# A change to a kernel

A Trainium2 kernel in raw Bass. Each change is traced through the code before it is run; then its result is given, and at the end why.

## The reference

~~~python
import numpy as np
import jax
import jax.numpy as jnp
def _softmax(x, axis=-1):
    return jax.nn.softmax(x, axis=axis)
def _gelu(x):
    return jax.nn.gelu(x, approximate=True)
def _silu(x):
    return jax.nn.silu(x)
def _sigmoid(x):
    return jax.nn.sigmoid(x)
def _layernorm(x, axis=-1, eps=1e-05):
    m = jnp.mean(x, axis=axis, keepdims=True)
    v = jnp.var(x, axis=axis, keepdims=True)
    return (x - m) / jnp.sqrt(v + eps)
def _scatter_add(tgt, idx, src, axis=0):
    return tgt.at[idx].add(src)
def _segment_sum(src, seg, n):
    return jax.ops.segment_sum(src, seg, n)
kernel_name = 'mk_adj_preln_d1_adj_r2_3937d6'
def setup_inputs(seed: int=0):
    np.random.seed(seed)
    _w = jnp.asarray
    def _rec_inputs():
        import jax
        import jax.numpy as jnp
        _gk = jax.random.key(seed)
        x = 7.22e-05 + 1 * jax.random.normal(jax.random.fold_in(_gk, 1), (8, 2048, 128), jnp.float32)
        _a = jax.random.bernoulli(jax.random.fold_in(_gk, 2), 0.000976562, (2048, 2048))
        _a = jnp.logical_or(_a, jnp.swapaxes(_a, -1, -2))
        _a = jnp.logical_or(_a, jnp.eye(2048, dtype=bool))
        _af = _a.astype(jnp.float32)
        _af = _af * jax.random.uniform(jax.random.fold_in(_gk, 3), (2048, 2048), jnp.float32, 0.05, 0.119748)
        adj = _af
        return (x, adj)
    x, adj = _rec_inputs()
    def _L0_gnn_setup():
        import jax, jax.numpy as jnp
        import numpy as np
        B, N, F_IN, F_OUT = (8, 2048, 128, 128)
        key = jax.random.key(seed)
        k1, k2, k3 = jax.random.split(key, 3)
        H = jax.random.normal(k1, (B, N, F_IN), dtype=jnp.float32)
        W = jax.random.normal(k2, (F_IN, F_OUT), dtype=jnp.float32) * (1.0 / np.sqrt(F_IN))
        A = jax.random.normal(k3, (N, N), dtype=jnp.float32) * (1.414 * np.sqrt(2.0 / (N + N)))
        return {'H': H, 'W': W, 'A': A}
    _L0_gnn_all = _L0_gnn_setup()
    _L0_gnn_in = {k: v for k, v in _L0_gnn_all.items() if k in ('W',)}
    del _L0_gnn_all
    return {'x': x, 'adj': adj, 'L0_gnn_W': _L0_gnn_in['W']}
def reference(x, adj, L0_gnn_W):
    import jax
    import jax.numpy as jnp
    def _L0_gnn_ref(H, W, A):
        import jax, jax.numpy as jnp
        import numpy as np
        B, N, F_IN, F_OUT = (8, 2048, 128, 128)
        HW = jnp.einsum('bnf,fo->bno', H, W)
        A_norm = jax.nn.relu((A + A.T) * 0.5)
        D = jnp.sum(A_norm, axis=1)
        D_safe = jnp.where(D > 0, D, 1.0)
        d_inv_sqrt = jnp.where(D > 0, D_safe ** (-0.5), 0.0)
        DAD = d_inv_sqrt[:, None] * A_norm * d_inv_sqrt[None, :]
        L_norm = jnp.eye(N, dtype=H.dtype) - DAD
        out = jnp.einsum('nm,bmo->bno', L_norm, HW)
        return jax.nn.relu(out)
    h = jnp.maximum(_layernorm(x, axis=-1), 0.0)
    x = x + _L0_gnn_ref(h, L0_gnn_W, adj)
    return x
_drawn_inputs = setup_inputs
def setup_inputs(seed=0):
    import zlib
    import numpy as np
    out = dict(_drawn_inputs(seed))
    spreads = {}
    factors = {}
    for name, (base, spread) in spreads.items():
        noise = np.random.default_rng([zlib.crc32(name.encode()), seed]).standard_normal(out[name].shape)
        drawn = base * np.exp(spread * noise) if base else spread * noise
        out[name] = jnp.asarray(drawn.astype(out[name].dtype))
    for name, factor in factors.items():
        out[name] = (out[name] * factor).astype(out[name].dtype)
    return out
~~~

## The kernel

This version passes the check below.

~~~python
from contextlib import ExitStack
import concourse.bass as bass
from concourse import mybir
from concourse.alu_op_type import AluOpType as ALU
F32 = mybir.dt.float32
F16 = mybir.dt.float16
U32 = mybir.dt.uint32
ACT = mybir.ActivationFunctionType
AX_X = mybir.AxisListType.X
P = 128
GRP = 4
WIDE = GRP * P
EPS = 1e-5
H_SCALE = 2.0 ** 10
W_SCALE = 2.0 ** 10
G_SCALE = 2.0 ** -18
DVE_MIRRORS = (3,)
LN_BATCH = 2
LN_SLOTS = 4
LN_OPS = 7
SPARES = 2
LEAD = 2
ACCS = 6
XN = 2
SUMS = 3
H_EARLY = 1
H_LEAD = 3
def gnn_layer(nc, x, adj, w, out):
    B, N, F = x.shape
    T = N // P
    G = T // GRP
    HALVES = B // GRP
    STAGES = HALVES * G
    TILES = STAGES * GRP
    STEPS = G * T
    assert (HALVES, F, w.shape[1]) == (2, P, P)
    steps = [(i, j) for j in range(G) for i in range(j + 1)]
    pairs = [s for s, (i, j) in enumerate(steps) if i < j]
    done = {}
    for s in range(len(steps)):
        left = [p for p in pairs if p < s and p not in done]
        done |= {p: s for p in left}
    mirrors_at = {s: [p for p in pairs if done[p] == s] for s in range(len(steps))}
    FRONT = len(steps)
    x_step = [1, 1, 2, 2, 3, 3, 4, 4, 5, 5, 6, 6, 7, 7, 9, 9]
    stat_slot = [s + 1 - FRONT for s in x_step[:14]] + [0, 0]
    h_slot = [max(0, u - H_LEAD) if u >= H_EARLY else -1 for u in range(T)]
    h_slot += [12 + 3 * k for k in range(T)]
    stat_slot += [h_slot[T + k - k % LN_BATCH] - 5 + k % LN_BATCH for k in range(T)]
    h_at, stat_at = {}, {}
    for u in range(HALVES * T):
        h_at.setdefault(h_slot[u], []).append(u)
        stat_at.setdefault(stat_slot[u], []).append(u)
    assert [u for slot in sorted(h_at) for u in h_at[slot]] == list(range(HALVES * T))
    assert [u for slot in sorted(stat_at) for u in stat_at[slot]] == list(range(HALVES * T))
    x_v = x.rearrange("(h b) (t p) f -> h t p b f", b=GRP, p=P)
    x_rows = x.rearrange("b (g i p) f -> b g p i f", i=GRP, p=P)
    out_rows = out.rearrange("b (g i p) f -> b g p i f", i=GRP, p=P)
    adj_v = adj.rearrange("(i k p) m -> i p k m", k=GRP, p=P)
    with ExitStack() as ctx:
        def sb(name, shape, dt=F32):
            return ctx.enter_context(nc.sbuf_tensor(name, shape, dt))
        def sem(name):
            return ctx.enter_context(nc.semaphore(name))
        S = sb("S", [P, T, N])
        L16 = S[:].bitcast(F16)
        hbuf = sb("hbuf", [P, HALVES * T, 2, WIDE], F16)
        spare = sb("spare", [P, SPARES, WIDE], F16)
        xn = sb("xn", [P, XN, WIDE])
        g16 = sb("g16", [P, 2, 2, WIDE], F16)
        res = sb("res", [P, 2, WIDE])
        sums = sb("sums", [P, SUMS, WIDE])
        dsv = sb("dsv", [P, 2, WIDE])
        ident = sb("ident", [P, P])
        w16 = sb("w16", [P, 2, P], F16)
        svec = sb("svec", [P, P])
        stats = sb("stats", [P, 2, GRP, 6])
        mv = sb("mv", [P, LN_SLOTS, GRP, 2])
        lnt = sb("lnt", [P, 2, 4, LN_BATCH * GRP])
        mhalf = sb("mhalf", [P, LN_BATCH * GRP])
        dsafe = sb("dsafe", [P, T])
        dpos = sb("dpos", [P, T])
        dneg = sb("dneg", [P, T])
        dminus = sb("dminus", [P, T])
        gmax = sb("gmax", [P, 4])
        ones, w_abs, w_raw, w_inv = (res[:, 0, i * P:(i + 1) * P] for i in range(4))
        w_sum, w_sb = (res[:, 1, i * P:(i + 1) * P] for i in range(2))
        deg = xn[:, 0, 0:4 * T].rearrange("p (i t) -> p i t", i=4)
        deg_part = xn[:, 1, 0:T * G].rearrange("p (t c) -> p t c", t=T)
        ps = ctx.enter_context(nc.psum_tensor("ps", [P, 8, WIDE], F32))
        def x_buf(u, b0=0, b1=GRP):
            home = hbuf[:, u + T if u < T else u].rearrange("p c w -> p (c w)").bitcast(F32)
            return home[:, b0 * P:b1 * P]
        def xn_buf(u, b0=0, b1=GRP):
            return x_buf(u, b0, b1) if u < T else xn[:, u % XN, b0 * P:b1 * P]
        def l_hi(t):
            if t < SPARES:
                return spare[:, t, :]
            g, mt = (t - SPARES) // T, (t - SPARES) % T
            return L16[:, mt, (2 * g + 1) * WIDE:(2 * g + 2) * WIDE]
        def l_lo(t):
            return L16[:, t % T, 2 * (t // T) * WIDE:(2 * (t // T) + 1) * WIDE]
        def s_piece(t):
            return S[:, t % T, (t // T) * WIDE:(t // T + 1) * WIDE]
        adj_in = [[sem(f"adj_in{i}_{j}") for j in range(G)] for i in range(G)]
        w_in = sem("w_in")
        x_in = [sem(f"x_in{u}") for u in range(T)]
        x2_in = [sem(f"x2_in{s}") for s in range(4)]
        sums_in = [sem(f"sums_in{s}") for s in range(SUMS)]
        out_done = [sem(f"out_done{s}") for s in range(SUMS)]
        ident_zero = sem("ident_zero")
        ident_ready = sem("ident_ready")
        w_chain = sem("w_chain")
        w_summed = sem("w_summed")
        a_turned = sem("a_turned")
        a_added = sem("a_added")
        s_ready = sem("s_ready")
        m_turned = sem("m_turned")
        m_taken_act = sem("m_taken_act")
        m_taken_dve = sem("m_taken_dve")
        deg_chain = sem("deg_chain")
        deg_safe = sem("deg_safe")
        deg_root = sem("deg_root")
        max_ready = sem("max_ready")
        max_turned = sem("max_turned")
        d_ready = sem("d_ready")
        stats_raw = sem("stats_raw")
        stats_ready = sem("stats_ready")
        ln_chain = sem("ln_chain")
        xn_ready = sem("xn_ready")
        h_hi_ready = sem("h_hi_ready")
        h_lo_ready = sem("h_lo_ready")
        s_diag = sem("s_diag")
        l_hi_ready = sem("l_hi_ready")
        l_lo_ready = sem("l_lo_ready")
        acc_done = sem("acc_done")
        g_hi_ready = sem("g_hi_ready")
        g_lo_ready = sem("g_lo_ready")
        prod_done = sem("prod_done")
        prod_taken = sem("prod_taken")
        dsv_ready = sem("dsv_ready")
        sum_ready = sem("sum_ready")
        def wait_x(eng, u):
            if u < T:
                eng.wait_ge(x_in[u], 16)
            else:
                eng.wait_ge(x2_in[u % 4], 16 * ((u - T) // 4 + 1))
        block = ctx.enter_context(nc.Block())
        @block.sync
        def _(sp):
            def load_x(u):
                done = x_in[u] if u < T else x2_in[u % 4]
                sp.dma_start(x_buf(u).rearrange("p (b f) -> p b f", b=GRP), x_v[u // T, u % T]).then_inc(done, 16)
            def load_sums(e):
                s, b = e // GRP, e % GRP
                sp.dma_start(sums[:, e % SUMS, :].rearrange("p (i f) -> p i f", i=GRP),
                             x_rows[GRP * (s // G) + b, s % G]).then_inc(sums_in[e % SUMS], 16)
            def store_sums(e):
                s, b = e // GRP, e % GRP
                sp.wait_ge(sum_ready, e + 1)
                sp.dma_start(out_rows[GRP * (s // G) + b, s % G],
                             sums[:, e % SUMS, :].rearrange("p (i f) -> p i f", i=GRP)).then_inc(out_done[e % SUMS], 16)
            def load_adj(i, j):
                sp.dma_start(S[:, GRP * i:GRP * (i + 1), j * WIDE:(j + 1) * WIDE],
                             adj_v[i][:, :, j * WIDE:(j + 1) * WIDE]).then_inc(adj_in[i][j], 16)
            sp.dma_start(w_raw, w).then_inc(w_in, 16)
            for s, (i, j) in enumerate(steps):
                load_adj(i, j)
                if i < j:
                    load_adj(j, i)
                for u in range(T):
                    if x_step[u] == s:
                        load_x(u)
            for e in range(SUMS):
                load_sums(e)
            for k in range(T):
                sp.wait_ge(h_hi_ready, k + 1)
                sp.wait_ge(h_lo_ready, k + 1)
                if k >= 4:
                    sp.wait_ge(x2_in[k % 4], 16 * (k // 4))
                load_x(T + k)
            for e in range(TILES):
                store_sums(e)
                if e + SUMS < TILES:
                    sp.wait_ge(out_done[e % SUMS], 16 * (e // SUMS + 1))
                    load_sums(e + SUMS)
            for s in range(SUMS):
                sp.wait_ge(out_done[s], 16 * ((TILES - 1 - s) // SUMS + 1))
        @block.gpsimd
        def _(pool):
            nc.gpsimd.memset(ident[:], 0.0).then_inc(ident_zero, 1)
            nc.gpsimd.memset(mhalf[:], -0.5).then_inc(ident_zero, 1)
            pool.wait_ge(ident_zero, 2)
            nc.gpsimd.affine_select(out=ident[:], in_=ident[:], compare_op=ALU.not_equal, fill=1.0, base=0,
                                    pattern=[[-1, P]], channel_multiplier=1).then_inc(ident_ready, 1)
            def normalise(first):
                k = first // LN_BATCH
                slot = first % LN_SLOTS
                neg_mean, v, y, t = (lnt[:, k % 2, i, :] for i in range(4))
                mean, var = (mv[:, slot:slot + LN_BATCH, :, i].rearrange("p u b -> p (u b)") for i in range(2))
                at = LN_OPS * k
                pool.wait_ge(stats_ready, first + LN_BATCH)
                nc.gpsimd.tensor_scalar(v, var, 1.0, EPS, ALU.mult, ALU.add).then_inc(ln_chain, 1)
                nc.gpsimd.tensor_scalar(neg_mean, mean, -1.0, 0.0, ALU.mult, ALU.add).then_inc(ln_chain, 1)
                pool.wait_ge(ln_chain, at + 1)
                nc.gpsimd.tensor_tensor(y, v, mhalf[:], ALU.pow).then_inc(ln_chain, 1)
                pool.wait_ge(ln_chain, at + 3)
                nc.gpsimd.tensor_tensor(t, v, y, ALU.mult).then_inc(ln_chain, 1)
                pool.wait_ge(ln_chain, at + 4)
                nc.gpsimd.tensor_tensor(t, t, y, ALU.mult).then_inc(ln_chain, 1)
                pool.wait_ge(ln_chain, at + 5)
                nc.gpsimd.tensor_scalar(t, t, -0.5 * H_SCALE, 1.5 * H_SCALE, ALU.mult, ALU.add).then_inc(ln_chain, 1)
                pool.wait_ge(ln_chain, at + 6)
                nc.gpsimd.tensor_tensor(y, y, t, ALU.mult).then_inc(ln_chain, 1)
                pool.wait_ge(ln_chain, at + 7)
                for u in range(first, first + LN_BATCH):
                    if u >= T + XN:
                        pool.wait_ge(h_lo_ready, u - XN + 1)
                    for b in range(GRP):
                        c = (u - first) * GRP + b
                        last = nc.gpsimd.tensor_scalar(xn_buf(u, b, b + 1), x_buf(u, b, b + 1), neg_mean[:, c:c + 1],
                                                       y[:, c:c + 1], ALU.add, ALU.mult)
                    last.then_inc(xn_ready, 1)
            def scale_rows(s):
                if s >= 2:
                    pool.wait_ge(prod_taken, GRP * (s - 1))
                g = s % G
                nc.gpsimd.tensor_tensor(
                    dsv[:, s % 2, :].rearrange("p (i f) -> p i f", i=GRP),
                    svec[:].unsqueeze(1).to_broadcast([P, GRP, P]),
                    dpos[:, GRP * g:GRP * (g + 1)].unsqueeze(2).to_broadcast([P, GRP, P]),
                    ALU.mult).then_inc(dsv_ready, 1)
            def add_x(e):
                pool.wait_ge(prod_taken, e + 1)
                pool.wait_ge(sums_in[e % SUMS], 16 * (e // SUMS + 1))
                nc.gpsimd.tensor_tensor(sums[:, e % SUMS, :], res[:, e % 2, :], sums[:, e % SUMS, :],
                                        ALU.add).then_inc(sum_ready, 1)
            for u in range(0, T, LN_BATCH):
                normalise(u)
            pool.wait_ge(d_ready, 2)
            for s in range(2):
                scale_rows(s)
            for tau in range(STEPS):
                for u in stat_at.get(tau - 1, []):
                    if u > T and u % LN_BATCH == LN_BATCH - 1:
                        normalise(u - LN_BATCH + 1)
                s = tau // T
                if s and 1 <= tau % T <= GRP:
                    add_x(GRP * (s - 1) + tau % T - 1)
                    if tau % T == GRP:
                        scale_rows(s + 1)
            for e in range(GRP * (G - 1), TILES):
                add_x(e)
                if e % GRP == GRP - 1 and G < e // GRP + 2 < STAGES:
                    scale_rows(e // GRP + 2)
        @block.scalar
        def _(act):
            act.wait_ge(ident_ready, 1)
            nc.scalar.activation(gmax[:, 3:4], ident[:, 0:1], ACT.Sqrt)
            def relu_s(s, k):
                i, j = steps[s]
                n = GRP * j + k
                act.wait_ge(a_added, GRP * s + k + 1)
                piece = S[:, n, i * WIDE:(i + 1) * WIDE]
                nc.scalar.activation(piece, piece, ACT.Relu, accum_out=deg_part[:, n, i:i + 1]).then_inc(s_ready, 1)
            def take_mirror(s, k):
                i, j = steps[s]
                r = GRP * i + k
                act.wait_ge(m_turned, GRP * pairs.index(s) + k + 1)
                nc.scalar.activation(S[:, r, j * WIDE:(j + 1) * WIDE], ps[:, 4 + k, :], ACT.Copy,
                                     accum_out=deg_part[:, r, j:j + 1]).then_inc(m_taken_act, 1)
            def split_h_hi(u):
                act.wait_ge(xn_ready, u + 1)
                nc.scalar.activation(hbuf[:, u, 0, :], xn_buf(u), ACT.Relu).then_inc(h_hi_ready, 1)
            def split_l_hi(t):
                if t >= SPARES:
                    act.wait_ge(l_lo_ready, t - SPARES + 1)
                g, mt = t // T, t % T
                if mt // GRP == g:
                    act.wait_ge(s_diag, mt + 1)
                nc.scalar.activation(l_hi(t), s_piece(t), ACT.Copy, scale=dneg[:, mt:mt + 1]).then_inc(l_hi_ready, 1)
            def split_g_hi(e):
                act.wait_ge(acc_done, e + 1)
                if e >= 2:
                    act.wait_ge(prod_done, e - 1)
                nc.scalar.activation(g16[:, e % 2, 0, :], ps[:, e % ACCS, :], ACT.Copy,
                                     scale=G_SCALE).then_inc(g_hi_ready, 1)
            for s in range(len(steps)):
                for k in range(GRP):
                    relu_s(s, k)
                    for p in mirrors_at[s]:
                        if k not in DVE_MIRRORS:
                            take_mirror(p, k)
                for u in h_at.get(s - FRONT, []):
                    split_h_hi(u)
            act.wait_ge(deg_safe, 1)
            nc.scalar.activation(deg[:, 1, :], dsafe[:], ACT.Sqrt).then_inc(deg_root, 1)
            act.wait_ge(d_ready, 1)
            for t in range(LEAD):
                split_l_hi(t)
            for tau in range(STEPS):
                s = tau // T
                if s and tau % T < GRP:
                    split_g_hi(GRP * (s - 1) + tau % T)
                if tau + LEAD < STEPS:
                    split_l_hi(tau + LEAD)
                for u in h_at.get(tau, []):
                    split_h_hi(u)
            for e in range(GRP * (G - 1), TILES):
                split_g_hi(e)
        @block.vector
        def _(dve):
            def statistics(u):
                wait_x(dve, u)
                if u >= LN_SLOTS:
                    dve.wait_ge(xn_ready, u - LN_SLOTS + 1)
                for b in range(GRP):
                    nc.vector.bn_stats(stats[:, u % 2, b, :], x_buf(u, b, b + 1)).then_inc(stats_raw, 1)
                for b in range(GRP):
                    dve.wait_ge(stats_raw, GRP * u + b + 1)
                    last = nc.vector.bn_aggr(mv[:, u % LN_SLOTS, b, :], stats[:, u % 2, b, :])
                last.then_inc(stats_ready, 1)
            def split_h_lo(u):
                dve.wait_ge(h_hi_ready, u + 1)
                nc.vector.scalar_tensor_tensor(hbuf[:, u, 1, :], xn_buf(u), 0.0, hbuf[:, u, 0, :], ALU.max,
                                               ALU.subtract).then_inc(h_lo_ready, 1)
            def add_transposed(s, k):
                i, j = steps[s]
                dve.wait_ge(a_turned, GRP * s + (k + 1 if i < j else GRP))
                piece = S[:, GRP * j + k, i * WIDE:(i + 1) * WIDE]
                nc.vector.tensor_tensor(piece, ps[:, k, :], piece, ALU.add).then_inc(a_added, 1)
            def take_mirror(s, k):
                i, j = steps[s]
                r = GRP * i + k
                dve.wait_ge(m_turned, GRP * pairs.index(s) + k + 1)
                nc.vector.tensor_scalar(S[:, r, j * WIDE:(j + 1) * WIDE], ps[:, 4 + k, :], 0.0, None, ALU.max, ALU.add,
                                        accum_out=deg_part[:, r, j:j + 1]).then_inc(m_taken_dve, 1)
            def take_diag(mt):
                d = S[:, mt, mt * P:(mt + 1) * P]
                nc.vector.scalar_tensor_tensor(d, ident[:], dminus[:, mt:mt + 1], d, ALU.mult, ALU.add).then_inc(s_diag, 1)
            def split_l_lo(t):
                dve.wait_ge(l_hi_ready, t + 1)
                nc.vector.scalar_tensor_tensor(l_lo(t), s_piece(t), dneg[:, t % T:t % T + 1], l_hi(t), ALU.mult,
                                               ALU.subtract).then_inc(l_lo_ready, 1)
            def split_g_lo(e):
                dve.wait_ge(g_hi_ready, e + 1)
                nc.vector.scalar_tensor_tensor(g16[:, e % 2, 1, :], ps[:, e % ACCS, :], G_SCALE, g16[:, e % 2, 0, :],
                                               ALU.mult, ALU.subtract).then_inc(g_lo_ready, 1)
            def take_product(e):
                dve.wait_ge(prod_done, e + 1)
                dve.wait_ge(dsv_ready, e // GRP + 1)
                if e >= 2:
                    dve.wait_ge(sum_ready, e - 1)
                nc.vector.scalar_tensor_tensor(res[:, e % 2, :], ps[:, 6 + e % 2, :], 0.0, dsv[:, e // GRP % 2, :],
                                               ALU.max, ALU.mult).then_inc(prod_taken, 1)
            nc.vector.memset(ones, 1.0).then_inc(w_chain, 1)
            dve.wait_ge(w_in, 16)
            nc.vector.scalar_tensor_tensor(w_abs, w_raw, -1.0, w_raw, ALU.mult, ALU.max).then_inc(w_chain, 1)
            dve.wait_ge(w_summed, 1)
            nc.vector.tensor_scalar(w_sum, ps[:, 6, 0:P], 1e-30, None, ALU.max).then_inc(w_chain, 1)
            dve.wait_ge(w_chain, 3)
            nc.vector.tensor_scalar(w_sum.bitcast(U32), w_sum.bitcast(U32), 0x7F800000, None,
                                    ALU.bitwise_and).then_inc(w_chain, 1)
            dve.wait_ge(w_chain, 4)
            nc.vector.reciprocal(w_inv, w_sum).then_inc(w_chain, 1)
            nc.vector.tensor_scalar(svec[:], w_sum, 1.0 / (H_SCALE * W_SCALE * G_SCALE), None, ALU.mult)
            dve.wait_ge(w_chain, 5)
            nc.vector.scalar_tensor_tensor(w_sb, w_raw, W_SCALE, w_inv, ALU.mult, ALU.mult).then_inc(w_chain, 1)
            dve.wait_ge(w_chain, 6)
            nc.vector.tensor_copy(w16[:, 0, :], w_sb).then_inc(w_chain, 1)
            dve.wait_ge(w_chain, 7)
            nc.vector.tensor_tensor(w16[:, 1, :], w_sb, w16[:, 0, :], ALU.subtract).then_inc(w_chain, 1)
            for s in range(len(steps)):
                for k in range(GRP):
                    add_transposed(s, k)
                for p in mirrors_at[s]:
                    for k in DVE_MIRRORS:
                        take_mirror(p, k)
                for u in stat_at.get(s - FRONT, []):
                    statistics(u)
                for u in h_at.get(s - FRONT, []):
                    split_h_lo(u)
            D, root, y, t = (deg[:, i, :] for i in range(4))
            top, scale, unscale = (gmax[:, i:i + 1] for i in range(3))
            dve.wait_ge(s_ready, GRP * len(steps))
            dve.wait_ge(m_taken_act, (GRP - len(DVE_MIRRORS)) * len(pairs))
            dve.wait_ge(m_taken_dve, len(DVE_MIRRORS) * len(pairs))
            nc.vector.reduce_sum(D, deg_part, AX_X).then_inc(deg_chain, 1)
            dve.wait_ge(deg_chain, 1)
            nc.vector.scalar_tensor_tensor(dsafe[:], D, 0.0, D, ALU.is_le, ALU.add).then_inc(deg_safe, 1)
            dve.wait_ge(deg_safe, 1)
            nc.vector.reduce_max(top, dsafe[:], AX_X).then_inc(max_ready, 1)
            nc.vector.tensor_scalar(dminus[:], dsafe[:], -1.0, None, ALU.mult).then_inc(deg_chain, 1)
            dve.wait_ge(deg_chain, 2)
            take_diag(0)
            dve.wait_ge(max_turned, 1)
            nc.vector.reduce_max(top, ps[:, 4, 0:P], AX_X).then_inc(deg_chain, 1)
            dve.wait_ge(deg_root, 1)
            nc.vector.reciprocal(y, root).then_inc(deg_chain, 1)
            dve.wait_ge(deg_chain, 3)
            nc.vector.tensor_scalar(unscale.bitcast(U32), top.bitcast(U32), 1, 0x7F800000, ALU.logical_shift_right,
                                    ALU.bitwise_and).then_inc(deg_chain, 1)
            dve.wait_ge(deg_chain, 4)
            nc.vector.tensor_tensor(t, dsafe[:], y, ALU.mult).then_inc(deg_chain, 1)
            dve.wait_ge(deg_chain, 5)
            nc.vector.reciprocal(scale, unscale).then_inc(deg_chain, 1)
            dve.wait_ge(deg_chain, 6)
            nc.vector.tensor_tensor(t, t, y, ALU.mult).then_inc(deg_chain, 1)
            dve.wait_ge(deg_chain, 8)
            nc.vector.tensor_scalar(t, t, -0.5, 1.5, ALU.mult, ALU.add).then_inc(deg_chain, 1)
            dve.wait_ge(deg_chain, 9)
            nc.vector.tensor_tensor(y, y, t, ALU.mult).then_inc(deg_chain, 1)
            dve.wait_ge(deg_chain, 10)
            nc.vector.tensor_scalar(dneg[:], y, scale, -2.0 ** (13 - 64), ALU.mult, ALU.mult).then_inc(d_ready, 1)
            nc.vector.tensor_scalar(dpos[:], y, unscale, 2.0 ** (64 - 13), ALU.mult, ALU.mult).then_inc(d_ready, 1)
            dve.wait_ge(d_ready, 1)
            for tau in range(STEPS):
                s = tau // T
                if tau == 0:
                    for t in range(LEAD):
                        take_diag(t + 1)
                        split_l_lo(t)
                if s and tau % T < GRP:
                    split_g_lo(GRP * (s - 1) + tau % T)
                if tau + LEAD < STEPS:
                    split_l_lo(tau + LEAD)
                if s and 1 <= tau % T <= GRP:
                    take_product(GRP * (s - 1) + tau % T - 1)
                for u in h_at.get(tau, []):
                    split_h_lo(u)
                if tau < T - LEAD - 1:
                    take_diag(tau + LEAD + 1)
                for u in stat_at.get(tau, []):
                    statistics(u)
            for e in range(GRP * (G - 1), TILES):
                split_g_lo(e)
                take_product(e)
        @block.tensor
        def _(pe):
            pe.wait_ge(w_chain, 2)
            nc.tensor.matmul(ps[:, 6, 0:P], ones, w_abs, start=True, stop=True).then_inc(w_summed, 1)
            pe.wait_ge(ident_ready, 1)
            def turn_adj(s, k):
                i, j = steps[s]
                n = GRP * j + k
                if s:
                    pe.wait_ge(a_added, GRP * (s - 1) + k + 1)
                for q in range(GRP):
                    last = nc.tensor.transpose(ps[:, k, q * P:(q + 1) * P], S[:, GRP * i + q, n * P:(n + 1) * P], ident[:])
                last.then_inc(a_turned, 1)
            def turn_mirror(s, k):
                i, j = steps[s]
                r, p = GRP * i + k, pairs.index(s)
                if p:
                    if k in DVE_MIRRORS:
                        pe.wait_ge(m_taken_dve, len(DVE_MIRRORS) * (p - 1) + DVE_MIRRORS.index(k) + 1)
                    else:
                        by_act = [q for q in range(GRP) if q not in DVE_MIRRORS]
                        pe.wait_ge(m_taken_act, len(by_act) * (p - 1) + by_act.index(k) + 1)
                for q in range(GRP):
                    last = nc.tensor.transpose(ps[:, 4 + k, q * P:(q + 1) * P], S[:, GRP * j + q, r * P:(r + 1) * P], ident[:])
                last.then_inc(m_turned, 1)
            for s, (i, j) in enumerate(steps):
                pe.wait_ge(adj_in[i][j], 16)
                if i < j:
                    pe.wait_ge(adj_in[j][i], 16)
                for k in range(GRP):
                    turn_adj(s, k)
                for p in mirrors_at[s]:
                    pe.wait_ge(s_ready, GRP * (p + 1))
                    for k in range(GRP):
                        turn_mirror(p, k)
            pe.wait_ge(max_ready, 1)
            nc.tensor.transpose(ps[:, 4, 0:P], gmax[:, 0:1].to_broadcast([P, P]), ident[:]).then_inc(max_turned, 1)
            def products(s, mt, blocks):
                half, g = s // G, s % G
                u, t = half * T + mt, g * T + mt
                for b in blocks:
                    e = GRP * s + b
                    if mt == 0 and e >= ACCS:
                        pe.wait_ge(g_lo_ready, e - ACCS + 1)
                    acc, cols = ps[:, e % ACCS, :], slice(b * P, (b + 1) * P)
                    nc.tensor.matmul(acc, hbuf[:, u, 0, cols], l_hi(t), start=(mt == 0), stop=False)
                    nc.tensor.matmul(acc, hbuf[:, u, 0, cols], l_lo(t), start=False, stop=False)
                    last = nc.tensor.matmul(acc, hbuf[:, u, 1, cols], l_hi(t), start=False, stop=(mt == T - 1))
                    if mt == T - 1:
                        last.then_inc(acc_done, 1)
            def multiply_w(e):
                pe.wait_ge(g_lo_ready, e + 1)
                if e == 0:
                    pe.wait_ge(w_chain, 8)
                if e >= 2:
                    pe.wait_ge(prod_taken, e - 1)
                for i in range(GRP):
                    acc, cols = ps[:, 6 + e % 2, i * P:(i + 1) * P], slice(i * P, (i + 1) * P)
                    nc.tensor.matmul(acc, g16[:, e % 2, 0, cols], w16[:, 0, :], start=True, stop=False)
                    nc.tensor.matmul(acc, g16[:, e % 2, 0, cols], w16[:, 1, :], start=False, stop=False)
                    last = nc.tensor.matmul(acc, g16[:, e % 2, 1, cols], w16[:, 0, :], start=False, stop=True)
                last.then_inc(prod_done, 1)
            for s in range(G):
                for mt in range(T - 2):
                    pe.wait_ge(l_lo_ready, s * T + mt + 1)
                    if s == 0:
                        pe.wait_ge(h_lo_ready, mt + 1)
                    if s and mt < 2:
                        products(s, mt, (0, 1))
                        if mt == 1:
                            multiply_w(GRP * (s - 1))
                            products(s, 0, (2, 3))
                            products(s, 1, (2, 3))
                            multiply_w(GRP * (s - 1) + 1)
                    else:
                        products(s, mt, range(GRP))
                        if s and mt < GRP:
                            multiply_w(GRP * (s - 1) + mt)
                pe.wait_ge(l_lo_ready, (s + 1) * T)
                if s == 0:
                    pe.wait_ge(h_lo_ready, T)
                for b in range(GRP):
                    products(s, T - 2, [b])
                    products(s, T - 1, [b])
            pe.wait_ge(h_lo_ready, HALVES * T)
            for s in range(G, STAGES):
                for b in range(GRP):
                    for mt in range(T):
                        products(s, mt, [b])
                        if s == G and b < 2 and mt % 6 == 5:
                            multiply_w(GRP * (G - 1) + 2 * b + mt // 6)
                        if (s > G or b == 3) and mt == 5:
                            multiply_w(GRP * s + b - 1)
                        if s == G and b == 2 and mt in (5, 11):
                            multiply_w(GRP * s + mt // 6)
            multiply_w(TILES - 1)
_INS = ["x", "adj", "L0_gnn_W"]
def kernel(**inputs):
    import numpy as _np
    import concourse.bacc as _bacc
    from concourse import mybir as _mybir
    from concourse.bass_utils import run_bass_kernel_spmd as _run
    nc = _bacc.Bacc("TRN2", target_bir_lowering=False, num_devices=1, dynamic_dma_scratch_size=1024)
    arrays, args = {}, []
    for name in _INS:
        a = _np.ascontiguousarray(inputs[name])
        arrays[f"in_{name}_dram"] = a
        args.append(nc.dram_tensor(f"in_{name}_dram", a.shape, _mybir.dt.from_np(a.dtype), kind="ExternalInput").ap())
    x = arrays["in_x_dram"]
    out = nc.dram_tensor("out_0_dram", x.shape, _mybir.dt.from_np(x.dtype), kind="ExternalOutput").ap()
    gnn_layer(nc, *args, out)
    r = _run(nc, [arrays], core_ids=[0])
    return r.results[0]["out_0_dram"]
~~~

## The check

Each version is built for the chip and then run in the instruction-level simulator with its race detector on. The run must end, and the outputs must be finite and agree with the reference within bounds. A version can fail by a data race, a semaphore race, a deadlock, NaN or inf, wrong values, a read of memory that it has not written, or a refusal by the build. The simulator fills memory that was never written with NaN and refuses most reads of bytes that still belong to an earlier tile. The race detector takes semaphore waits and drains, with what follows from them, as order. Queue order serves between TensorE's matmuls and transposes, except in the row-tile case below; on another engine it does not order a compute instruction's write after an earlier compute instruction's read, whatever the distance. It also counts as data races, when nothing orders them, two engines on one PSUM bank and 32-partition quadrant, reads included; two matmuls from different row tiles of one tiling mode into one bank and quadrant; and two Pool instructions in which different Q7 cores both read or both write the same 16 partitions, the cores being counted from each operand's start partition. A wait on an engine's compute instruction covers its earlier compute instructions. Most reads of SBUF or PSUM bytes last written under another tensor's name are refused, padding included.

## Change 1, to the kernel above

~~~diff
--- before.py
+++ after.py
@@ -19,21 +19,22 @@
 LN_SLOTS = 4
 LN_OPS = 7
 SPARES = 2
-LEAD = 2
+LEAD = 6
+PAIR = 2
+W_AT = (3, 5)
 ACCS = 6
 XN = 2
 SUMS = 3
-H_EARLY = 1
-H_LEAD = 3
 def gnn_layer(nc, x, adj, w, out):
     B, N, F = x.shape
     T = N // P
     G = T // GRP
-    HALVES = B // GRP
-    STAGES = HALVES * G
-    TILES = STAGES * GRP
+    QUARTERS = B // PAIR
+    UNITS = T // PAIR
+    STAGES = QUARTERS * G
+    TILES = STAGES * PAIR
     STEPS = G * T
-    assert (HALVES, F, w.shape[1]) == (2, P, P)
+    assert (QUARTERS, F, w.shape[1]) == (4, P, P)
     steps = [(i, j) for j in range(G) for i in range(j + 1)]
     pairs = [s for s, (i, j) in enumerate(steps) if i < j]
     done = {}
@@ -42,18 +43,18 @@
         done |= {p: s for p in left}
     mirrors_at = {s: [p for p in pairs if done[p] == s] for s in range(len(steps))}
     FRONT = len(steps)
-    x_step = [1, 1, 2, 2, 3, 3, 4, 4, 5, 5, 6, 6, 7, 7, 9, 9]
-    stat_slot = [s + 1 - FRONT for s in x_step[:14]] + [0, 0]
-    h_slot = [max(0, u - H_LEAD) if u >= H_EARLY else -1 for u in range(T)]
-    h_slot += [12 + 3 * k for k in range(T)]
-    stat_slot += [h_slot[T + k - k % LN_BATCH] - 5 + k % LN_BATCH for k in range(T)]
+    x_step = [1, 2, 3, 4, 5, 6, 9, 9]
+    stat_slot = [s + 1 - FRONT for s in x_step[:6]] + [0, 0]
+    h_slot = [-2, -1, 0, 0, 0, 2, 4, 6]
+    h_slot += [16 + 6 * k for k in range(UNITS)] + [68 + 6 * k for k in range(2 * UNITS)]
+    stat_slot += [h_slot[UNITS + k - k % LN_BATCH] - 8 + k % LN_BATCH for k in range(3 * UNITS)]
     h_at, stat_at = {}, {}
-    for u in range(HALVES * T):
+    for u in range(QUARTERS * UNITS):
         h_at.setdefault(h_slot[u], []).append(u)
         stat_at.setdefault(stat_slot[u], []).append(u)
-    assert [u for slot in sorted(h_at) for u in h_at[slot]] == list(range(HALVES * T))
-    assert [u for slot in sorted(stat_at) for u in stat_at[slot]] == list(range(HALVES * T))
-    x_v = x.rearrange("(h b) (t p) f -> h t p b f", b=GRP, p=P)
+    assert [u for slot in sorted(h_at) for u in h_at[slot]] == list(range(QUARTERS * UNITS))
+    assert [u for slot in sorted(stat_at) for u in stat_at[slot]] == list(range(QUARTERS * UNITS))
+    x_v = x.rearrange("(h b) (u i p) f -> h u i p b f", b=PAIR, i=PAIR, p=P)
     x_rows = x.rearrange("b (g i p) f -> b g p i f", i=GRP, p=P)
     out_rows = out.rearrange("b (g i p) f -> b g p i f", i=GRP, p=P)
     adj_v = adj.rearrange("(i k p) m -> i p k m", k=GRP, p=P)
@@ -64,7 +65,7 @@
             return ctx.enter_context(nc.semaphore(name))
         S = sb("S", [P, T, N])
         L16 = S[:].bitcast(F16)
-        hbuf = sb("hbuf", [P, HALVES * T, 2, WIDE], F16)
+        hbuf = sb("hbuf", [P, QUARTERS * UNITS, 2, WIDE], F16)
         spare = sb("spare", [P, SPARES, WIDE], F16)
         xn = sb("xn", [P, XN, WIDE])
         g16 = sb("g16", [P, 2, 2, WIDE], F16)
@@ -89,10 +90,10 @@
         deg_part = xn[:, 1, 0:T * G].rearrange("p (t c) -> p t c", t=T)
         ps = ctx.enter_context(nc.psum_tensor("ps", [P, 8, WIDE], F32))
         def x_buf(u, b0=0, b1=GRP):
-            home = hbuf[:, u + T if u < T else u].rearrange("p c w -> p (c w)").bitcast(F32)
+            home = hbuf[:, u + 2 * UNITS if u < 2 * UNITS else u].rearrange("p c w -> p (c w)").bitcast(F32)
             return home[:, b0 * P:b1 * P]
         def xn_buf(u, b0=0, b1=GRP):
-            return x_buf(u, b0, b1) if u < T else xn[:, u % XN, b0 * P:b1 * P]
+            return x_buf(u, b0, b1) if u < 2 * UNITS else xn[:, u % XN, b0 * P:b1 * P]
         def l_hi(t):
             if t < SPARES:
                 return spare[:, t, :]
@@ -104,7 +105,7 @@
             return S[:, t % T, (t // T) * WIDE:(t // T + 1) * WIDE]
         adj_in = [[sem(f"adj_in{i}_{j}") for j in range(G)] for i in range(G)]
         w_in = sem("w_in")
-        x_in = [sem(f"x_in{u}") for u in range(T)]
+        x_in = [sem(f"x_in{u}") for u in range(2 * UNITS)]
         x2_in = [sem(f"x2_in{s}") for s in range(4)]
         sums_in = [sem(f"sums_in{s}") for s in range(SUMS)]
         out_done = [sem(f"out_done{s}") for s in range(SUMS)]
@@ -141,24 +142,26 @@
         dsv_ready = sem("dsv_ready")
         sum_ready = sem("sum_ready")
         def wait_x(eng, u):
-            if u < T:
-                eng.wait_ge(x_in[u], 16)
+            if u < 2 * UNITS:
+                eng.wait_ge(x_in[u], 16 * PAIR)
             else:
-                eng.wait_ge(x2_in[u % 4], 16 * ((u - T) // 4 + 1))
+                eng.wait_ge(x2_in[u % 4], 16 * PAIR * ((u - 2 * UNITS) // 4 + 1))
         block = ctx.enter_context(nc.Block())
         @block.sync
         def _(sp):
             def load_x(u):
-                done = x_in[u] if u < T else x2_in[u % 4]
-                sp.dma_start(x_buf(u).rearrange("p (b f) -> p b f", b=GRP), x_v[u // T, u % T]).then_inc(done, 16)
+                done = x_in[u] if u < 2 * UNITS else x2_in[u % 4]
+                for i in range(PAIR):
+                    sp.dma_start(x_buf(u, PAIR * i, PAIR * (i + 1)).rearrange("p (b f) -> p b f", b=PAIR),
+                                 x_v[u // UNITS, u % UNITS, i]).then_inc(done, 16)
             def load_sums(e):
-                s, b = e // GRP, e % GRP
+                s, b = e // PAIR, e % PAIR
                 sp.dma_start(sums[:, e % SUMS, :].rearrange("p (i f) -> p i f", i=GRP),
-                             x_rows[GRP * (s // G) + b, s % G]).then_inc(sums_in[e % SUMS], 16)
+                             x_rows[PAIR * (s // G) + b, s % G]).then_inc(sums_in[e % SUMS], 16)
             def store_sums(e):
-                s, b = e // GRP, e % GRP
+                s, b = e // PAIR, e % PAIR
                 sp.wait_ge(sum_ready, e + 1)
-                sp.dma_start(out_rows[GRP * (s // G) + b, s % G],
+                sp.dma_start(out_rows[PAIR * (s // G) + b, s % G],
                              sums[:, e % SUMS, :].rearrange("p (i f) -> p i f", i=GRP)).then_inc(out_done[e % SUMS], 16)
             def load_adj(i, j):
                 sp.dma_start(S[:, GRP * i:GRP * (i + 1), j * WIDE:(j + 1) * WIDE],
@@ -168,18 +171,25 @@
                 load_adj(i, j)
                 if i < j:
                     load_adj(j, i)
-                for u in range(T):
+                for u in range(UNITS):
                     if x_step[u] == s:
                         load_x(u)
+            for u in range(UNITS, 2 * UNITS):
+                load_x(u)
             for e in range(SUMS):
                 load_sums(e)
-            for k in range(T):
+            def reload_x(k):
                 sp.wait_ge(h_hi_ready, k + 1)
                 sp.wait_ge(h_lo_ready, k + 1)
                 if k >= 4:
-                    sp.wait_ge(x2_in[k % 4], 16 * (k // 4))
-                load_x(T + k)
+                    sp.wait_ge(x2_in[k % 4], 16 * PAIR * (k // 4))
+                load_x(2 * UNITS + k)
+            for k in range(UNITS):
+                reload_x(k)
             for e in range(TILES):
+                for k in range(UNITS, 2 * UNITS):
+                    if h_slot[k] // T == e / PAIR:
+                        reload_x(k)
                 store_sums(e)
                 if e + SUMS < TILES:
                     sp.wait_ge(out_done[e % SUMS], 16 * (e // SUMS + 1))
@@ -214,7 +224,7 @@
                 nc.gpsimd.tensor_tensor(y, y, t, ALU.mult).then_inc(ln_chain, 1)
                 pool.wait_ge(ln_chain, at + 7)
                 for u in range(first, first + LN_BATCH):
-                    if u >= T + XN:
+                    if u >= 2 * UNITS + XN:
                         pool.wait_ge(h_lo_ready, u - XN + 1)
                     for b in range(GRP):
                         c = (u - first) * GRP + b
@@ -223,7 +233,7 @@
                     last.then_inc(xn_ready, 1)
             def scale_rows(s):
                 if s >= 2:
-                    pool.wait_ge(prod_taken, GRP * (s - 1))
+                    pool.wait_ge(prod_taken, PAIR * (s - 1))
                 g = s % G
                 nc.gpsimd.tensor_tensor(
                     dsv[:, s % 2, :].rearrange("p (i f) -> p i f", i=GRP),
@@ -235,24 +245,22 @@
                 pool.wait_ge(sums_in[e % SUMS], 16 * (e // SUMS + 1))
                 nc.gpsimd.tensor_tensor(sums[:, e % SUMS, :], res[:, e % 2, :], sums[:, e % SUMS, :],
                                         ALU.add).then_inc(sum_ready, 1)
-            for u in range(0, T, LN_BATCH):
+            for u in range(0, UNITS, LN_BATCH):
                 normalise(u)
             pool.wait_ge(d_ready, 2)
             for s in range(2):
                 scale_rows(s)
-            for tau in range(STEPS):
+            for tau in range(T * STAGES):
                 for u in stat_at.get(tau - 1, []):
-                    if u > T and u % LN_BATCH == LN_BATCH - 1:
+                    if u > UNITS and u % LN_BATCH == LN_BATCH - 1:
                         normalise(u - LN_BATCH + 1)
                 s = tau // T
-                if s and 1 <= tau % T <= GRP:
-                    add_x(GRP * (s - 1) + tau % T - 1)
-                    if tau % T == GRP:
+                if s and tau % T in W_AT:
+                    add_x(PAIR * (s - 1) + W_AT.index(tau % T))
+                    if tau % T == W_AT[-1] and s + 1 < STAGES:
                         scale_rows(s + 1)
-            for e in range(GRP * (G - 1), TILES):
-                add_x(e)
-                if e % GRP == GRP - 1 and G < e // GRP + 2 < STAGES:
-                    scale_rows(e // GRP + 2)
+            for b in range(PAIR):
+                add_x(TILES - PAIR + b)
         @block.scalar
         def _(act):
             act.wait_ge(ident_ready, 1)
@@ -298,16 +306,16 @@
             act.wait_ge(d_ready, 1)
             for t in range(LEAD):
                 split_l_hi(t)
-            for tau in range(STEPS):
+            for tau in range(T * STAGES):
                 s = tau // T
-                if s and tau % T < GRP:
-                    split_g_hi(GRP * (s - 1) + tau % T)
+                if s and tau % T < PAIR:
+                    split_g_hi(PAIR * (s - 1) + tau % T)
                 if tau + LEAD < STEPS:
                     split_l_hi(tau + LEAD)
                 for u in h_at.get(tau, []):
                     split_h_hi(u)
-            for e in range(GRP * (G - 1), TILES):
-                split_g_hi(e)
+            for b in range(PAIR):
+                split_g_hi(TILES - PAIR + b)
         @block.vector
         def _(dve):
             def statistics(u):
@@ -348,10 +356,10 @@
                                                ALU.mult, ALU.subtract).then_inc(g_lo_ready, 1)
             def take_product(e):
                 dve.wait_ge(prod_done, e + 1)
-                dve.wait_ge(dsv_ready, e // GRP + 1)
+                dve.wait_ge(dsv_ready, e // PAIR + 1)
                 if e >= 2:
                     dve.wait_ge(sum_ready, e - 1)
-                nc.vector.scalar_tensor_tensor(res[:, e % 2, :], ps[:, 6 + e % 2, :], 0.0, dsv[:, e // GRP % 2, :],
+                nc.vector.scalar_tensor_tensor(res[:, e % 2, :], ps[:, 6 + e % 2, :], 0.0, dsv[:, e // PAIR % 2, :],
                                                ALU.max, ALU.mult).then_inc(prod_taken, 1)
             nc.vector.memset(ones, 1.0).then_inc(w_chain, 1)
             dve.wait_ge(w_in, 16)
@@ -414,27 +422,27 @@
             nc.vector.tensor_scalar(dneg[:], y, scale, -2.0 ** (13 - 64), ALU.mult, ALU.mult).then_inc(d_ready, 1)
             nc.vector.tensor_scalar(dpos[:], y, unscale, 2.0 ** (64 - 13), ALU.mult, ALU.mult).then_inc(d_ready, 1)
             dve.wait_ge(d_ready, 1)
-            for tau in range(STEPS):
+            for tau in range(T * STAGES):
                 s = tau // T
                 if tau == 0:
                     for t in range(LEAD):
                         take_diag(t + 1)
                         split_l_lo(t)
-                if s and tau % T < GRP:
-                    split_g_lo(GRP * (s - 1) + tau % T)
+                if s and tau % T < PAIR:
+                    split_g_lo(PAIR * (s - 1) + tau % T)
                 if tau + LEAD < STEPS:
                     split_l_lo(tau + LEAD)
-                if s and 1 <= tau % T <= GRP:
-                    take_product(GRP * (s - 1) + tau % T - 1)
+                if s and tau % T in W_AT:
+                    take_product(PAIR * (s - 1) + W_AT.index(tau % T))
                 for u in h_at.get(tau, []):
                     split_h_lo(u)
                 if tau < T - LEAD - 1:
                     take_diag(tau + LEAD + 1)
                 for u in stat_at.get(tau, []):
                     statistics(u)
-            for e in range(GRP * (G - 1), TILES):
-                split_g_lo(e)
-                take_product(e)
+            for b in range(PAIR):
+                split_g_lo(TILES - PAIR + b)
+                take_product(TILES - PAIR + b)
         @block.tensor
         def _(pe):
             pe.wait_ge(w_chain, 2)
@@ -473,16 +481,17 @@
             pe.wait_ge(max_ready, 1)
             nc.tensor.transpose(ps[:, 4, 0:P], gmax[:, 0:1].to_broadcast([P, P]), ident[:]).then_inc(max_turned, 1)
             def products(s, mt, blocks):
-                half, g = s // G, s % G
-                u, t = half * T + mt, g * T + mt
+                g = s % G
+                u, t = s // G * UNITS + mt // PAIR, g * T + mt
                 for b in blocks:
-                    e = GRP * s + b
+                    e = PAIR * s + b
                     if mt == 0 and e >= ACCS:
                         pe.wait_ge(g_lo_ready, e - ACCS + 1)
-                    acc, cols = ps[:, e % ACCS, :], slice(b * P, (b + 1) * P)
-                    nc.tensor.matmul(acc, hbuf[:, u, 0, cols], l_hi(t), start=(mt == 0), stop=False)
-                    nc.tensor.matmul(acc, hbuf[:, u, 0, cols], l_lo(t), start=False, stop=False)
-                    last = nc.tensor.matmul(acc, hbuf[:, u, 1, cols], l_hi(t), start=False, stop=(mt == T - 1))
+                    acc, at = ps[:, e % ACCS, :], (mt % PAIR * PAIR + b) * P
+                    h_hi, h_lo = (hbuf[:, u, i, at:at + P] for i in range(2))
+                    nc.tensor.matmul(acc, h_hi, l_hi(t), start=(mt == 0), stop=False)
+                    nc.tensor.matmul(acc, h_hi, l_lo(t), start=False, stop=False)
+                    last = nc.tensor.matmul(acc, h_lo, l_hi(t), start=False, stop=(mt == T - 1))
                     if mt == T - 1:
                         last.then_inc(acc_done, 1)
             def multiply_w(e):
@@ -497,39 +506,22 @@
                     nc.tensor.matmul(acc, g16[:, e % 2, 0, cols], w16[:, 1, :], start=False, stop=False)
                     last = nc.tensor.matmul(acc, g16[:, e % 2, 1, cols], w16[:, 0, :], start=False, stop=True)
                 last.then_inc(prod_done, 1)
-            for s in range(G):
-                for mt in range(T - 2):
-                    pe.wait_ge(l_lo_ready, s * T + mt + 1)
-                    if s == 0:
-                        pe.wait_ge(h_lo_ready, mt + 1)
-                    if s and mt < 2:
-                        products(s, mt, (0, 1))
-                        if mt == 1:
-                            multiply_w(GRP * (s - 1))
-                            products(s, 0, (2, 3))
-                            products(s, 1, (2, 3))
-                            multiply_w(GRP * (s - 1) + 1)
-                    else:
-                        products(s, mt, range(GRP))
-                        if s and mt < GRP:
-                            multiply_w(GRP * (s - 1) + mt)
-                pe.wait_ge(l_lo_ready, (s + 1) * T)
-                if s == 0:
-                    pe.wait_ge(h_lo_ready, T)
-                for b in range(GRP):
-                    products(s, T - 2, [b])
-                    products(s, T - 1, [b])
-            pe.wait_ge(h_lo_ready, HALVES * T)
-            for s in range(G, STAGES):
-                for b in range(GRP):
-                    for mt in range(T):
-                        products(s, mt, [b])
-                        if s == G and b < 2 and mt % 6 == 5:
-                            multiply_w(GRP * (G - 1) + 2 * b + mt // 6)
-                        if (s > G or b == 3) and mt == 5:
-                            multiply_w(GRP * s + b - 1)
-                        if s == G and b == 2 and mt in (5, 11):
-                            multiply_w(GRP * s + mt // 6)
+            for s in range(STAGES - 1):
+                for mt in range(T):
+                    if s < G:
+                        pe.wait_ge(l_lo_ready, s * T + mt + 1)
+                    if s % G == 0 and mt % PAIR == 0:
+                        pe.wait_ge(h_lo_ready, s // G * UNITS + mt // PAIR + 1)
+                    products(s, mt, range(PAIR))
+                    if s and mt in W_AT:
+                        multiply_w(PAIR * (s - 1) + W_AT.index(mt))
+            for b in range(PAIR):
+                for mt in range(T):
+                    products(STAGES - 1, mt, [b])
+                    if b == 0 and mt in W_AT:
+                        multiply_w(TILES - 2 * PAIR + W_AT.index(mt))
+                    if b == 1 and mt == W_AT[-1]:
+                        multiply_w(TILES - PAIR)
             multiply_w(TILES - 1)
 _INS = ["x", "adj", "L0_gnn_W"]
 def kernel(**inputs):
~~~

### Trace

1. Diff, in order.
 - Constants: `LEAD` 2→6, `PAIR` 2, `W_AT` (3, 5). With T=16, G=4: QUARTERS 4, UNITS 8, STAGES 16, TILES 32, STEPS 64.
 - Slot tables: `x_step`, `stat_slot`, `h_slot` are rebuilt for 32 units; `x_v` is re-split.
 - `hbuf` keeps 32 units; the boundary for x homes is written `2 * UNITS` = 16, as before.
 - `x_in`, `x2_in` and `wait_x`: two DMAs per unit, counts of 32.
 - SP: units 8..15 are loaded early, `reload_x` is split between the front and the store loop.
 - Pool, ACT, DVE: loops of 256 taus, two tiles per stage, `W_AT` for products.
 - PE: new indices in `products`, new stage loops, banks 0..5 and 6..7.

2. Does the builder stop on an assert or a shape? `h_slot` is -2,-1,0,0,0,2,4,6, then 16,22,...,58, then 68,74,...,158: 8+8+16 entries, ascending. `stat_slot` is -8..-3,0,0, then 8,9,20,21,32,33,44,45,60,61,72,73,...,144,145. Both list asserts hold, and slot -8 is step s=2 with FRONT=10. `hbuf` totals 32 units as before, so space and semaphore counts are unchanged. The new load `x_buf(u, PAIR * i, PAIR * (i + 1))` is [128, 2, 128] against `x_v[h, u, i]`, [128, 2, 128]. Legal.

3. Does the column order agree? The DMA puts row block mt=2u'+i, batch b, at column (2i+b)·128. `products` uses `(mt % PAIR * PAIR + b) * P` and `u = s // G * UNITS + mt // PAIR`. For s=5, mt=7, b=1: unit 11, column 3·128. It matches. Statistics and `normalise` work per 128-column block, so the content of a block does not matter to them. Output rows `PAIR * (s // G) + b, s % G` match the quarter's batches.

4. Can a wait on x be met early, with two DMAs on one semaphore? The Trainium skill's DMA page warns that two in flight may mix their increments. Here `wait_x` asks for 32, the whole of both. For reuse of `x2_in`, `sp.wait_ge(x2_in[k % 4], 16 * PAIR * (k // 4))` precedes the next pair: k=4 waits 32, k=8 waits 64, k=15 waits 96. No partial count can satisfy a reader.

5. Does a reload overwrite live x? Unit k<16 lives in `hbuf[16+k]`, normalised in place; its last readers are `split_h_hi(k)` and `split_h_lo(k)`. `reload_x` waits both at k+1. Units 8..15, loaded without a wait, land in hbuf[24..31], never used before. h for units 0..15 goes to hbuf[0..15], no x home. For u≥16 h overwrites its own x, but ACT waits `xn_ready`, after Pool copied it to `xn`. Closed.

6. Does `xn` still hold `deg` or an older unit? The first write is `normalise(16)` at Pool tau 62, after `stats_ready` 18, which DVE raises after all degree work. Unit 18 onwards waits `h_lo_ready` u-1, so unit u-2 has been read by ACT and DVE. That orders it.

7. Question: does LEAD=6 overwrite S pieces? `l_hi(t)` for t≥2 is the upper half of piece t-2, and ACT waits `l_lo_ready` t-1, so `split_l_lo(t-2)` has finished reading. Low halves are written only by their own piece's split, as before. Diagonals: `take_diag(0)`, then 1..6 at tau 0, then tau+7 for tau<9, giving 7..15: sixteen in all. ACT's t=1 waits `s_diag` 2; t=20 (mt=4) at tau 14 waits 5. DVE issues `take_diag(t + 1)` before `split_l_lo(t)`, so the chain runs.

8. Start of the pipeline as a possible cycle. Statistics 0..5 come at s=2..7, x loaded one step earlier. h units 0 and 1 at s=8, 9 need `xn_ready` 2. At tau 0 DVE does h 2,3,4 before statistics 6,7; unit 4 needs `normalise(4)`, `stats_ready` 6, already there. `normalise(6)` then gets 8, in time for h 6 and 7 at tau 4,6. `u > UNITS` keeps unit 7 from being normalised twice, and unit 9 triggers `normalise(8)` at tau 10, before h at 16.

9. Middle trips. `normalise(18)` at Pool tau 74 waits h_lo of units 16 (tau 68) and 17 (tau 74); DVE at tau 74 needs only `normalise(16)`. Products at 67, 69 lie before it on both queues. `normalise(24)` at 110 waits units 22 (104) and 23 (110), the same shape. `statistics(16)` at tau 60 wants `xn_ready` 13, given at Pool tau 34. No cycle.

10. SP could block. At e=2 it waits for h 8..10 (tau 28) after storing e=0,1, whose sums come at 19 and 21. At e=4 it waits for units 11..13 (tau 46), needing products 2,3 at 35,37: `sums` for e=2 was preloaded, for e=3 loaded after store 0. At e=6 units 14,15 (tau 58) need adds 4,5 at 51,53: their loads followed stores 1,2. So none waits on a store behind it. Final waits 11, 11, 10 times 16 equal the store counts.

11. PSUM. Tiles e use bank e%6; at mt=0, e≥6, PE waits `g_lo_ready` e-5, so e=6 in stage 3 waits for tile 0. DVE's read follows ACT's through `g_hi_ready`, so those two do not meet on a bank. `multiply_w` waits `prod_taken` e-1 for banks 6/7. The Trainium skill's PSUM page says a start clears a whole bank's bits; the two b groups sit in different banks, and each i group in bank 6/7 finishes before the next starts. Clear.

12. Removed PE waits: the closing `h_lo_ready` 32 is gone. The new loop waits at `s % G == 0`, every even mt: s=12, mt=14 waits 24+7+1=32. Stage 15 follows stage 12 on PE, and stages 0..3 wait each `l_lo_ready`. Covered.

13. `g16`, `res`, `dsv`: split e waits `prod_done` e-1, product e waits `sum_ready` e-1. `scale_rows(s)` waits `prod_taken` 2(s-1), which is all of stage s-2. Pool issues scales 0,1, then 2..15 as s runs 1..14, so `dsv_ready` reaches 16 for e=31.

14. Tail. The main loops handle tiles 0..29. PE in stage 15 does `multiply_w` 28, 29 in b=0, 30 in b=1 at mt=5, then 31. ACT's split 30 wants `acc_done` 31 and `prod_done` 29; both precede. DVE alternates split 30, product 30, split 31, product 31, and PE's 31 wants `prod_taken` 30, given. It drains.

15. Weighing: no fault followed from any line. The riskiest new access is the mid-run reload of hbuf[24..31], closed by `sp.wait_ge(h_lo_ready, k + 1)` with `h_hi_ready`; next is the deeper LEAD, closed by `act.wait_ge(l_lo_ready, t - SPARES + 1)`. Arithmetic per tile is unchanged. The forecast is a pass.

Verdict before the run: it passes the check (chance of passing: 88 in 100).

### Result

The version passed the check.

## Why change 1 passed

A near version deadlocked:

~~~text
DeadlockException: Deadlock detected!
simulate(): machine quiescent with 56 timeline(s) still parked — deadlock:
  core 0 I-1102: parked on SemWait { wait: SyncWait { sync_type: semaphore, id: 162, ant_name: Some("xn_ready"), wait_mode: sem_ge_imm, wait_value: Some(15), wait_reg: None }, receive_overhead_ns: 8 }
  core 0 I-172: parked on SemWait { wait: SyncWait { sync_type: semaphore, id: 163, ant_name: Some("h_hi_ready"), wait_mode: sem_ge_imm, wait_value: Some(15), wait_reg: None }, receive_overhead_ns: 0 }
[cut]
~~~

From that version to this one:

~~~diff
--- before.py
+++ after.py
@@ -179,5 +179,5 @@
             for e in range(SUMS):
                 load_sums(e)
-            for k in range(2 * UNITS):
+            def reload_x(k):
                 sp.wait_ge(h_hi_ready, k + 1)
                 sp.wait_ge(h_lo_ready, k + 1)
@@ -185,5 +185,10 @@
                     sp.wait_ge(x2_in[k % 4], 16 * PAIR * (k // 4))
                 load_x(2 * UNITS + k)
+            for k in range(UNITS):
+                reload_x(k)
             for e in range(TILES):
+                for k in range(UNITS, 2 * UNITS):
+                    if h_slot[k] // T == e / PAIR:
+                        reload_x(k)
                 store_sums(e)
                 if e + SUMS < TILES:
~~~

The easiest place to break was the SP queue, where the `h_hi_ready` and `h_lo_ready` waits of the reloads share one in-order program with the stores. The near version ran `for k in range(2 * UNITS)` before any `store_sums`.

Its message shows SP-type and ACT-type waits: `h_hi_ready` 15, which fits the reload of k=14 (`split_h_lo(14)` on DVE waits for the same count, and the message names no engine), and `xn_ready` 15, which is `split_h_hi(14)`. `normalise(14)` stands at Pool tau 46. Before it, at tau 37, stands `add_x(3)`, which needs `sums_in[0]` at 32. That load follows `store_sums(0)`, which stood behind the reload loop. `normalise(12)` at tau 34 had given `xn_ready` 14, so 15 fits. The Pool wait is cut from the message, so it is the likely third link.

Here only k=0..7 precede the stores. The line `if h_slot[k] // T == e / PAIR:` puts k=8..10 at e=2, k=11..13 at e=4 and k=14, 15 at e=6. By e=6, stores 0..5 and loads 3..8 are issued, so `add_x` 3, 4 and 5 (taus 37, 51, 53) have their sums.

The original kernel also reloaded 16 units first, but Pool normalised all T units before its first `add_x`. The rule, from the code: a queue must not wait for work that needs a later DMA of its own.

The trace in hindsight. The forecast was right. Step 10 decided it: it followed the SP queue through e=2, 4 and 6 and found that the sums for e=3, 4 and 5 are loaded after stores 0, 1 and 2, ahead of the reloads at e=4 and e=6, which is the order the near version lacked. Step 15 named the overwrite of hbuf[24..31] as the riskiest access, while the run of the near version shows the wait order of step 10 to be the tighter place.

Recounted: one clause is false. Step 10 says that units 14 and 15 need adds 4 and 5. Pool runs `normalise(14)` at tau 46, before those adds at 51 and 53, and products 4 and 5, which DVE runs before h 15, wait only for `sum_ready` 3 and 4, so adds 0 to 3 are enough. It is stores 4 and 5, ahead of the reloads at e=6, that need adds 4 and 5. Their loads do follow stores 1 and 2, so the conclusion of step 10 stands. 

The pass supports the closures of steps 8 to 10 on cycles and of steps 5 and 7 on overwrites, in the simulator only; the chip was not run. No step rested on left-out lines.

To carry over. When a change delays the production of units whose buffers an in-order DMA queue reloads, check each reload's wait: nothing it depends on may need a load or store that stands later on that same queue.
